# A change to a kernel

A Trainium2 kernel in Tile. Each change is traced through the code before it is run; then its result is given, and at the end why.

## The kernel

This version passes the check below. Parts that the changes do not touch are left out, as marked.

~~~python
import math
from contextlib import ExitStack
import concourse.bass as bass
import concourse.tile as tile
from concourse import mybir
from concourse._compat import with_exitstack
from concourse.bass import ds, ts
from concourse.masks import make_identity
F32 = mybir.dt.float32
I32 = mybir.dt.int32
AF = mybir.ActivationFunctionType
ALU = mybir.AluOpType
AX = mybir.AxisListType
PSUM = bass.MemoryType.PSUM
P = 128
NH = 16
DH = 8
EPS = 1e-5
PATH = [(3, 0), (3, 1), (0, 1), (0, 2), (1, 2), (3, 2)]
PAIR_AT = [1, 2, 6, 7, 11, 12]
BORDERS = {(0, 0): (1, 1), (0, 1): (0, 0), (1, 0): (3, 3), (1, 1): (2, 0), (2, 1): (4, 2)}
@with_exitstack
# ... lines 23 to 42 left out
):
    nc = tc.nc
    B, L, D = x.shape
    M, C = ctx_768.shape[1:]
    R, _, E = Wg.shape
    F = W1.shape[2]
    NF = F // P
    BB = 4
    NB = B // BB
    TB = BB * L
# ... lines 53 to 61 left out
        def __getattr__(self, name):
            f = getattr(nc.gpsimd, name)
            return lambda *a, **kw: tc.keep_in_program_order(f(*a, **kw))
    gp = Pinned()
    const = ctx.enter_context(tc.tile_pool(name="const", bufs=1))
    keep = ctx.enter_context(tc.tile_pool(name="keep", bufs=1))
    work = ctx.enter_context(tc.tile_pool(name="work", bufs=2))
    small = ctx.enter_context(tc.tile_pool(name="small", bufs=3))
    p_m = ctx.enter_context(tc.tile_pool(name="p_m", bufs=2, space=PSUM))
    scope = ExitStack()
    p_tr = scope.enter_context(tc.tile_pool(name="p_tr", bufs=2, space=PSUM))
    p_sc = scope.enter_context(tc.tile_pool(name="p_sc", bufs=2, space=PSUM))
    def banks2(name):
        return p_sc.tile([P, 2, 512], F32, tag="sc", name=name)
    def bank_tr(name):
        return p_tr.tile([P, 512], F32, tag="tr", name=name)
    def bank(name):
        return p_m.tile([P, 512], F32, tag="m", name=name)
    x_sb = keep.tile([P, B, D], F32, name="x_sb")
    ctx_sb = keep.tile([M, B, C], F32, name="ctx_sb")
    wkv_n = const.tile([P, 2, C], F32, name="wkv_n")
    wq_n = const.tile([D, D], F32, name="wq_n")
    cols_n = const.tile([E * NF, P], F32, name="cols_n")
    bqc = const.tile([P, 1], F32, name="bqc")
    wkT = const.tile([C + 1, D], F32, name="wkT")
    wvT = const.tile([C + 1, D], F32, name="wvT")
    nc.scalar.dma_start(wkv_n, Wkv.rearrange("(t p) c -> p t c", p=P))
    wg_sb = const.tile([D, R, E], F32, name="wg_sb")
# ... lines 90 to 94 left out
    ident = const.tile([P, P], F32, name="ident")
# ... lines 96 to 108 left out
    NROW = R * E + 2
    row_n = const.tile([1, NROW], F32, name="row_n")
# ... lines 111 to 115 left out
    bo_row = const.tile([1, D], F32, name="bo_row")
    nc.sync.dma_start(bo_row, bo.rearrange("(o d) -> o d", o=1))
    wo_n = const.tile([D, D], F32, name="wo_n")
    nc.sync.dma_start(wo_n, Wo)
    blk = const.tile([P, 2 * D], F32, name="blk")
    zero = const.tile([P, P], F32, name="zero")
    nc.vector.memset(zero, 0.0)
    ones = const.tile([1, P], F32, name="ones")
    nc.vector.memset(ones, 1.0)
    half = const.tile([P, BB], F32, name="half")
    nc.vector.memset(half, -0.5)
    HG = 4
    NG = NH // HG
    GW = HG * DH
    hmask = const.tile([P, HG], F32, name="hmask")
    NHALF = 2
    NT = B // NHALF
    NP = len(PATH)
    CW, ID, RW = 2 * D, 2 * D + E, 2 * D + 8
    rows = [keep.tile([P, NT, RW], F32, name=f"rows{i}") for i in range(NHALF)]
    hot = [keep.tile([P, P], F32, name=f"hot{i}") for i in range(NHALF)]
    GR = 32
    NR = P // GR
    cws = [keep.tile([P, P], F32, name=f"cws{i}") for i in range(NHALF)]
    def row(b, lo, n):
        return rows[b // NT][:, b % NT, lo : lo + n]
    akeep = ctx.enter_context(tc.tile_pool(name="akeep", bufs=1))
    MP = P // 2
    MR = M - MP
    HR = NH // 2
    HP = HG // 2
    vm = [akeep.tile([P, BB, HP * (D + 2 * DH)], F32, name=f"vm{i}") for i in range(2)]
    vr = [akeep.tile([HR * MR, BB, D], F32, name=f"vr{i}") for i in range(2)]
    nc.vector.memset(vm[0], 0.0)
    CT = 2 * MP + HR * MR
    ctxT = [akeep.tile([C + 1, BB, CT], F32, name=f"ctxT{i}") for i in range(2)]
    ctx0 = akeep.tile([C + 1, BB, M], F32, name="ctx0")
    gp.memset(ctx0[C : C + 1, :, :], 1.0)
    one = akeep.tile([P, HP, GW], F32, name="one")
# ... lines 155 to 158 left out
    one_r = akeep.tile([HR * MR, D], F32, name="one_r")
    def fill_left():
        gp.memset(one_r, 1.0)
        for base, sign in ((0, 1), (MR - 1, -1)):
            gp.affine_select(
                out=one_r, in_=one_r, compare_op=ALU.is_ge, fill=0.0, base=base,
                pattern=[[0, 2], [-sign * MR, HR], [0, DH]], channel_multiplier=sign,
            )
    wg_rows = const.tile([P, R, E, D], F32, name="wg_rows")
    W_2, W_B, WW = F, F + NF * D, F + NF * D + NF
    wall = const.tile([P, E, WW], F32, name="wall")
    dram = ctx.enter_context(tc.tile_pool(name="dram", bufs=1, space=bass.MemoryType.DRAM))
    wg_turned = dram.tile([R * E, D], F32, name="wg_turned")
    def load_experts():
        nc.sync.dma_start(wall[:, :, 0:W_2], W1.rearrange("e d f -> d e f"))
        for e in range(E):
            nc.sync.dma_start(
                wall[:, e, W_2:W_B].rearrange("p (c d) -> p c d", d=D),
                W2[e].rearrange("(c p) d -> p c d", p=P),
            )
        for g in range(NR):
            for t in range(2):
                at = g * GR + t * E
                nc.sync.dma_start(blk[at : at + E, ts(t, D)], b2)
    class Norm:
        def __init__(self, n, tag):
            self.mv = small.tile([P, n, 2], F32, tag=f"mv{tag}", name=f"mv{tag}")
            self.rstd = small.tile([P, n], F32, tag=f"rstd{tag}", name=f"rstd{tag}")
            self.n = n
        def stats(self, i, row):
            st = small.tile([P, 6], F32, tag="st", name="st")
            nc.vector.bn_stats(st, row)
            nc.vector.bn_aggr(self.mv[:, i, :], st)
        def scale(self):
            nc.vector.tensor_scalar(self.rstd, self.mv[:, :, 1], EPS, None, ALU.add)
            gp.tensor_tensor(self.rstd, self.rstd, half[:, 0 : self.n], ALU.pow)
        def apply(self, i, dst, row, eng):
            eng.tensor_scalar(
                dst, row, self.mv[:, i, 0:1], self.rstd[:, i : i + 1], ALU.subtract, ALU.mult
            )
    awork = ctx.enter_context(tc.tile_pool(name="awork", bufs=2))
    class SumNorm(Norm):
        def stats(self, i, row):
            mean, sq = self.mv[:, i, 0:1], self.mv[:, i, 1:2]
            junk = awork.tile([P, D], F32, tag="summed", name="summed")
            nc.scalar.activation(junk, row, AF.Identity, scale=1.0 / D, accum_out=mean)
            junk = awork.tile([P, D], F32, tag="summed", name="summed")
            nc.scalar.activation(junk, row, AF.Square, bias=mean, scale=-1.0, accum_out=sq)
        def scale(self):
            gp.tensor_scalar(self.rstd, self.mv[:, :, 1], 1.0 / D, EPS, ALU.mult, ALU.add)
            gp.tensor_tensor(self.rstd, self.rstd, half[:, 0 : self.n], ALU.pow)
    def mm(*args, **kw):
        nc.tensor.matmul(*args, **kw)
    def tp(*args):
        nc.tensor.transpose(*args)
    rows_b = const.tile([P, NROW], F32, name="rows_b")
    bo_b = const.tile([P, D], F32, name="bo_b")
    woT = const.tile([D, D], F32, name="woT")
    tg = const.tile([P, 2], F32, name="tg")
    NX = 6
    NPT = NP * NT
    NK = NPT + NP + 2 * NX
    num_p = const.tile([P, NT], I32, name="num_p")
    num = const.tile([P, NT], F32, name="num")
    edge = const.tile([P, 2, NT], F32, name="edge")
    tie = const.tile([P, E, E], F32, name="tie")
    steps_e = const.tile([P, 2, NP], F32, name="steps_e")
    below = const.tile([P, P], F32, name="below")
    ones_pp = const.tile([P, P], F32, name="ones_pp")
    before = const.tile([P, NK], F32, name="before")
    def routing_constants():
# ... lines 230 to 236 left out
        num_i = const.tile([P, NT], I32, name="num_i")
        g.iota(num_i, pattern=[[1, NT]], base=0, channel_multiplier=0)
        g.tensor_copy(num, num_i)
        edge_i = const.tile([P, 2, NT], I32, name="edge_i")
# ... lines 241 to 260 left out
        keys = const.tile([P, P], F32, name="keys")
        k3 = keys.rearrange("p (c t) -> p c t", t=NT)
        for at in range(E * E):
# ... lines 264 to 270 left out
        cols_k = const.tile([P, NK], F32, name="cols_k")
# ... lines 272 to 285 left out
        key_p = const.tile([P, 1], F32, name="key_p")
        nc.vector.tensor_reduce(key_p, keys, AX.X, ALU.add)
        nc.vector.tensor_scalar(before, cols_k, key_p, None, ALU.is_gt)
    curp = ctx.enter_context(tc.tile_pool(name="curp", bufs=2))
    sorted_rows = [dram.tile([NT * P, RW], F32, name=f"sorted{i}") for i in range(NHALF)]
    GATE_1, GATE_2 = 5, 10
    lgs, plans, loads = {}, {}, {}
    def after(ins, other, why):
        tc.add_manual_dep(
            ins.ins, other.ins.name,
            mybir.DependencyInfo(mybir.DependencyClass.Sync, mybir.DependencyReason.DATA),
            reason=why,
        )
    def advance(steps, n=None):
        while n is None or n > 0:
            try:
                next(steps)
            except StopIteration:
                return
            if n is not None:
                n -= 1
    def turn_rows(h, g, dst, ring=bank):
        ps = ring("ps_c")
        for j in range(BB):
            tp(ps[:, ts(j, P)], rows[h][:, g * BB + j, 0:D], ident)
        nc.scalar.copy(dst, ps)
    def turn_logits(h, g, ring=bank):
        gT = curp.tile([D, TB], F32, tag="gT", name="gT")
        turn_rows(h, g, gT, ring)
        return gT
    def logits(r, gT, ps=None):
        if ps is None:
            ps = bank("ps_lg")
        for j in range(BB):
            mm(ps[:, ts(j, E)], gT[:, ts(j, P)], wg_sb[:, r, :], start=True, stop=True)
        return ps
    def add_bg(h, r, g, ps):
        if g == 0:
            lgs[h] = small.tile([P, NT, E], F32, tag="lg", name="lg")
        nc.vector.tensor_tensor(
            lgs[h][:, ts(g, BB), :],
            ps[:, : BB * E].rearrange("p (t e) -> p t e", e=E),
            rows_b[:, ts(r, E)].unsqueeze(1).to_broadcast([P, BB, E]),
            ALU.add,
        )
    prods = {}
    def multiply(h, r, t, behind=None):
        prods[h, t] = work.tile([P, E, D], F32, tag="lp", name="lp", bufs=4)
        ins = gp.tensor_tensor(
            prods[h, t], rows[h][:, t, 0:D].unsqueeze(1).to_broadcast([P, E, D]), wg_rows[:, r],
            ALU.mult,
        )
        if behind is not None:
            after(ins, behind, "one tile for each piece of work")
    def sum_up(h, t):
        if h not in lgs:
            lgs[h] = small.tile([P, NT, E], F32, tag="lg", name="lg")
        nc.vector.tensor_reduce(lgs[h][:, t, :], prods.pop((h, t)), AX.X, ALU.add)
    def add_bg_all(h, r):
        nc.vector.tensor_tensor(
            lgs[h], lgs[h], rows_b[:, ts(r, E)].unsqueeze(1).to_broadcast([P, NT, E]), ALU.add
        )
    def gate(h, eng=nc.vector):
        lg = lgs.pop(h)
        n = NT
        d = small.tile([P, n, E, E], F32, tag="d", name="d")
# ... lines 352 to 361 left out
        top = small.tile([P, n, E], F32, tag="rank", name="rank")
# ... lines 363 to 374 left out
        mx = small.tile([P, n, 1], F32, tag="gmx", name="gmx")
# ... lines 376 to 379 left out
        dm = small.tile([P, n, E], F32, tag="dm", name="dm")
        nc.vector.tensor_tensor(dm, top, lg, ALU.mult)
        yield
        d2 = small.tile([P, n, 1], F32, tag="d2", name="d2")
# ... lines 384 to 393 left out
    def count(h):
        ps = bank("ps_n")
        mm(ps[:, :P], hot[h], ones_pp, start=True, stop=True)
        cnt = small.tile([P, P], F32, tag="cnt", name="cnt")
        nc.scalar.copy(cnt, ps[:, :P])
        return cnt
    def pairs_of(tile):
        return tile[:, NT:].rearrange("p (i n) -> p i n", i=3)[:, :, 0 : 2 * NT]
    def route(h, cnt):
        ps = bank("ps_pos")
        mm(ps[:, :NK], cnt, before, start=True, stop=False)
        mm(
            ps[:, :NPT].rearrange("p (i n) -> p i n", i=3), below, pairs_of(hot[h]),
            start=False, stop=True,
        )
        return ps
    def places(h, ps):
        pm = small.tile([P, NP, NT], F32, tag="pm", name="pm")
# ... lines 412 to 417 left out
        pos = small.tile([P, NT], F32, tag="pos", name="pos")
        nc.vector.tensor_reduce(pos, pm.rearrange("p c t -> p t c"), AX.X, ALU.add)
        pos_i = small.tile([P, NT], I32, tag="pos_i", name="pos_i")
        nc.vector.tensor_scalar(pos_i, pos, 4.0, None, ALU.mult)
        start = small.tile([P, NP + 2 * NX], F32, tag="start", name="start")
        nc.vector.tensor_copy(start, ps[:, NPT:NK])
        return pos_i, start
    def scatter(h, pos_i, t, done, behind):
        ins = nc.gpsimd.indirect_dma_start(
            out=sorted_rows[h],
            out_offset=bass.IndirectOffsetOnAxis(ap=pos_i[:, t : t + 1], axis=0),
            in_=rows[h][:, t, :],
            in_offset=None,
        )
        for other in done:
            tc.declare_no_dep(ins.ins, other.ins.name, reason="rows of their own")
        for ld in loads.get(h, []):
            after(ins, ld, "the rows before were loaded")
        if behind is not None:
            after(ins, behind, "one store for each piece of work")
        done.append(ins)
    def load(h, done):
        loads[h] = []
        for g in range(NT // BB):
            ins = nc.sync.dma_start(
                rows[h][:, ts(g, BB), :],
                sorted_rows[h].rearrange("(t p) w -> p t w", p=P)[:, ts(g, BB), :],
            )
            for st in done:
                after(ins, st, "all rows were stored")
            loads[h].append(ins)
    def plan(h, start):
        v = nc.vector
        n_e = 2 * NT
        nums = small.tile([P, n_e + NX], F32, tag="nums", name="nums")
        z = small.tile([P, NT, NP], F32, tag="z", name="z")
# ... lines 454 to 458 left out
        z2 = small.tile([P, NT, 2, NP], F32, tag="z2", name="z2")
# ... lines 460 to 468 left out
        y = small.tile([P, NX, NT - 1], F32, tag="y", name="y")
# ... lines 470 to 476 left out
        nums_i = small.tile([1, n_e + NX], I32, tag="nums_i", name="nums_i")
        v.tensor_copy(nums_i, nums[0:1, :])
        yield
        act = small.tile([P, 2, NX], F32, tag="act", name="act")
# ... lines 481 to 486 left out
        sel = small.tile([P, n_e, E], F32, tag="sel", name="sel")
# ... lines 488 to 492 left out
        selx = small.tile([P, NX, NT], F32, tag="selx", name="selx")
# ... lines 494 to 503 left out
    def take(h):
        return curp.tile([D, NT * P], F32, tag="curT", name="curT")
    def turn_half(h, g, c):
        turn_rows(h, g, c[:, ts(g, TB)])
    def turn_weights2(h):
        ps = bank("ps_cw")
        tp(ps[:, :P], cws[h], ident)
        cwT = curp.tile([P, P], F32, tag="cwT", name="cwT")
        nc.scalar.copy(cwT, ps[:, :P])
        return cwT
    def biases(cwT):
        pss = []
        for g, ps in enumerate((
            p_h.tile([P, 512], F32, tag="h", name="ps_bh"),
            p_y.tile([P, 512], F32, tag="y", name="ps_by"),
            bank("ps_b2"),
            bank("ps_b2"),
        )):
            at = slice(g * GR, (g + 1) * GR)
            mm(ps[:, : 2 * D], cwT[at, :], blk[at, :], start=True, stop=True)
            pss.append(ps)
        return pss
    def add_biases(h, g, pss):
        at = rows[h][:, ts(g, 2), 0:D]
        nc.vector.tensor_tensor(
            at, at, pss[g][:, : 2 * D].rearrange("p (t d) -> p t d", d=D), ALU.add
        )
    def keep_weights(h):
        nc.vector.tensor_copy(
            cws[h].rearrange("p (g c) -> p g c", c=GR)[:, :, 0 : 2 * E]
            .rearrange("p g (t e) -> p g t e", e=E),
            rows[h][:, :, CW:ID].rearrange("p (g t) e -> p g t e", t=2),
        )
    def piece_weights(h, sel, selx):
        cw = rows[h][:, :, CW:ID]
        w = small.tile([P, NT, 2, E], F32, tag="pw", name="pw")
# ... lines 540 to 543 left out
        pw = small.tile([P, 2 * NT], F32, tag="pws", name="pws")
        nc.vector.tensor_reduce(pw, w.rearrange("p t k e -> p (t k) e"), AX.X, ALU.add)
        wx = small.tile([P, 3, 2, NT], F32, tag="pwx", name="pwx")
# ... lines 547 to 551 left out
        pwx = small.tile([P, NX], F32, tag="pwxs", name="pwxs")
        nc.vector.tensor_reduce(pwx, wx.rearrange("p i j t -> p (i j) t"), AX.X, ALU.add)
        return pw, pwx
    def warm(n):
        ps = banks2("ps_warm")
        for _ in range(n):
            mm(ps[:, 0, :P], zero, zero, start=True, stop=True)
    junk = const.tile([1, 1], F32, name="junk")
    nc.scalar.copy(junk, zero[0:1, 0:1])
    wqT = const.tile([D, D], F32, name="wqT")
    def warm_tr(n):
        ps = bank_tr("ps_warm")
        for _ in range(n):
            mm(ps[:, :P], zero, zero, start=True, stop=True)
    def turn_wkv():
        ps = bank("ps_wkv")
        for t in range(2):
            tp(ps[:C, ts(t, P)], wkv_n[:, t, :], ident)
        for t, w in ((0, wkT), (1, wvT)):
            nc.vector.tensor_copy(
                w[0:C, :].rearrange("c (h d) -> c h d", d=DH),
                ps[:C, : 2 * D].rearrange("c (h t d) -> c t h d", t=2, d=DH)[:, t],
            )
    def turn_wq():
        ps = bank_tr("ps_wq")
        tp(ps[:, :P], wq_n, ident)
        nc.scalar.copy(wqT, ps[:, :P])
    kT = akeep.tile([D, B, M], F32, name="kT")
    qT = [akeep.tile([D, TB], F32, name=f"qT{i}") for i in range(NB)]
    norms = {}
    def norm_of(table, kind, b, n):
        norm = kind(n, f"{n}{kind.__name__[0]}")
        for j in range(n):
            table[b + j] = norm, j
    def stats_x(b):
        norm, j = norms[b]
        norm.stats(j, x_sb[:, b, :])
    def norm_x(b, eng):
        norm, j = norms[b]
        norm.apply(j, row(b, 0, D), x_sb[:, b, :], eng)
    def turn_ctx(i):
        ps = bank("ps_ct")
        for j in range(BB):
            tp(ps[:C, ts(j, M)], ctx_sb[:, i * BB + j, :], ident[:M, :M])
        if i == 0:
            nc.scalar.copy(ctx0[0:C, :, :].rearrange("c b m -> c (b m)"), ps[:C, : BB * M])
        else:
            spread_ctx(
                ctxT[i % 2][0:C, :, :], ps[:C, : BB * M].rearrange("c (b m) -> c b m", m=M)
            )
    def spread_ctx(dst, src):
        for lo, n, m0, m1 in ((0, 2, 0, MP), (2 * MP, HR, MP, M)):
            nc.scalar.copy(
                dst[:, :, lo : lo + n * (m1 - m0)].rearrange("c b (n m) -> c b n m", n=n),
                src[:, :, m0:m1].unsqueeze(2).to_broadcast([src.shape[0], BB, n, m1 - m0]),
            )
    def keys(i):
        ps = bank("ps_k")
        mm(
            ps[:, : BB * M].rearrange("d (b m) -> d b m", m=M), wkT,
            ctxT[i % 2][:, :, MP : MP + M] if i else ctx0, start=True, stop=True,
        )
        nc.scalar.copy(kT[:, ts(i, BB), :].rearrange("d b m -> d (b m)"), ps[:, : BB * M])
    xnTs = {}
    def turn_x(i, lo=0, hi=BB):
        ps = bank("ps_xt")
        for j in range(lo, hi):
            tp(ps[:, ts(j, P)], row(i * BB + j, 0, D), ident)
        at = slice(lo * P, hi * P)
        xnTs[i] = awork.tile([P, TB], F32, tag="xnT", name="xnT")
        nc.scalar.copy(xnTs[i][:, at], ps[:, at])
    def queries(i, lo=0, hi=BB):
        ps = bank("ps_q")
        at = slice(lo * P, hi * P)
        mm(ps[:, at], wqT, xnTs.pop(i)[:, at], start=True, stop=True)
        nc.scalar.activation(qT[i][:, at], ps[:, at], AF.Identity, bias=bqc)
    pss_v = {}
    def values(i, done=True):
        ps = pss_v[i] = bank("ps_v")
        for j in range(BB):
            mm(ps[:, ts(j, D)], ctxT[i % 2][:, j, 0 : 2 * MP], wvT, start=True, stop=True)
        if done:
            for j in range(BB):
                values_done(i, j, nc.scalar.copy)
    def values_done(i, j, copy):
        for k in range(2):
            copy(
                vm[i % 2][ts(k, MP), j, :]
                .rearrange("m (j n) -> m j n", j=HP)[:, :, k * DH : k * DH + D]
                .rearrange("m j (g n) -> m j g n", g=NG)[:, :, :, 0:DH],
                pss_v[i][ts(k, MP), ts(j, D)]
                .rearrange("m (g j k d) -> m k j g d", g=NG, j=HP, k=2)[:, k],
            )
    def values_left(i):
        ps = bank("ps_vr")
        for j in range(BB):
            mm(
                ps[: HR * MR, ts(j, D)], ctxT[i % 2][:, j, 2 * MP : CT], wvT,
                start=True, stop=True,
            )
        v = ps[: HR * MR, :].rearrange("m (b d) -> m b d", d=D)
        if i == 0:
            return v
        left = awork.tile([HR * MR, BB, D], F32, tag="left", name="left", bufs=1)
        nc.scalar.copy(left, v)
        values_left_done(i, left, gp)
    def values_left_done(i, v, eng):
        eng.tensor_tensor(
            vr[i % 2], v, one_r.unsqueeze(1).to_broadcast([HR * MR, BB, D]), ALU.mult
        )
    def spread_keys(b, eng=gp):
        km = awork.tile([D, HG, M], F32, tag="km", name="km")
        eng.tensor_tensor(
            km,
            kT[:, b, :].unsqueeze(1).to_broadcast([D, HG, M]),
            hmask.unsqueeze(2).to_broadcast([D, HG, M]),
            ALU.mult,
        )
        return km
    beats = []
    def scores(b, km):
        q = qT[b // BB][:, ts(b % BB, L)]
        scs = []
        for u in range(2):
            sc = banks2("sc")
            for g in range(2):
                at = slice((2 * u + g) * GW, (2 * u + g + 1) * GW)
                mm(
                    sc[:, g, : HG * M],
                    q[at, :],
                    km[at, :, :].rearrange("d h m -> d (h m)"),
                    start=True,
                    stop=True,
                )
            scs.append(sc)
        return scs
    def weights(scs, then=None):
        ex = awork.tile([P, NH * M], F32, tag="ex", name="ex")
        left = ex[:, NH * MP :].rearrange("l (h m) -> l h m", m=MR)
        d = awork.tile([P, NH, M], F32, tag="d", name="d", bufs=1)
        for u, sc in enumerate(scs):
            sv = sc[:, :, : HG * M].rearrange("l g (h m) -> l g h m", m=M)
            mx = small.tile([P, 2, HG], F32, tag="mx", name="mx")
            beats.append(nc.vector.tensor_reduce(mx, sv, AX.X, ALU.max))
            if u and then:
                then()
            nc.vector.tensor_tensor(
                d[:, ts(u, HR), :].rearrange("l (g h) m -> l g h m", h=HG),
                sv,
                mx.unsqueeze(3).to_broadcast([P, 2, HG, M]),
                ALU.subtract,
            )
            nc.scalar.activation(
                ex[:, ts(u, HR * MP)].rearrange("l (h m) -> l h m", m=MP),
                d[:, ts(u, HR), 0:MP], AF.Exp, scale=1.0 / math.sqrt(DH),
            )
        nc.scalar.activation(left, d[:, :, MP:M], AF.Exp, scale=1.0 / math.sqrt(DH))
        return ex
    def turn_weights(ex, exT, u):
        ps = bank_tr("ps_tr")
        if u < 2:
            for j in range(HR // 2):
                tp(ps[:, ts(j, L)], ex[:, ts(u * HR // 2 + j, 2 * MP)], ident)
            nc.scalar.copy(exT[:, ts(u, TB)], ps)
        else:
            for j in range(2):
                at = NH * MP + j * HR * MR
                tp(ps[: HR * MR, ts(j, L)], ex[:, at : at + HR * MR], ident)
            nc.scalar.copy(exT[: HR * MR, 2 * TB :], ps[: HR * MR, : 2 * L])
    def attend(b, exT):
        ps = bank("ps_av")
        i, j = b // BB % 2, b % BB
        for w in range(2):
            for k in range(HP + 1):
                for g in range(NG):
                    at = slice(g * GW, (g + 1) * GW)
                    if k < HP:
                        v = vm[i][:, j, k * D + g * GW : k * D + (g + 1) * GW]
                        weights, lo = one[:, k, :] if w == 0 else v, (g * HP + k) * L
                        moving = exT[:, lo : lo + L]
                    else:
                        weights = one_r[:, at] if w == 0 else vr[i][:, j, at]
                        lo = 2 * TB + g // 2 * L
                        moving = exT[: HR * MR, lo : lo + L]
                    mm(ps[at, ts(w, L)], weights, moving, start=(k == 0), stop=(k == HP))
        return ps
    def over_sums(ps):
        rs = awork.tile([D, L], F32, tag="rs", name="rs")
        nc.vector.reciprocal(rs, ps[:, 0:L])
        oT = awork.tile([D, L], F32, tag="oT", name="oT")
        beats.append(nc.vector.tensor_tensor(oT, ps[:, ts(1, L)], rs, ALU.mult))
        return oT
    def put_out(b, oT, bank):
        ps = bank("ps_o")
        mm(ps[:, :D], oT, woT, start=True, stop=True)
        nc.vector.scalar_tensor_tensor(
            row(b, D, D), ps[:, :D], tg[:, 0:1], x_sb[:, b, :],
            ALU.mult, ALU.add,
        )
    norms0 = Norm(1, "b"), Norm(1, "c"), Norm(BB - 2, "d")
    norms0[0].stats(0, x_sb[:, 0, :])
    norms0[0].scale()
    nc.vector.tensor_reduce(
        hmask, ident.rearrange("p (g k d) -> p k g d", k=HG, d=DH), AX.XY, ALU.add
    )
    fill_left()
    warm(6)
    norms0[0].apply(0, row(0, 0, D), x_sb[:, 0, :], nc.vector)
    turn_wkv()
    turn_ctx(0)
    warm_tr(1)
    turn_wq()
    turn_x(0, 0, 1)
    warm_tr(2)
    norms0[1].stats(0, x_sb[:, 1, :])
    norms0[1].scale()
    keys(0)
    warm_tr(1)
    queries(0, 0, 1)
    warm_tr(3)
    for j in range(2, BB):
        norms0[2].stats(j - 2, x_sb[:, j, :])
    norms0[2].scale()
    kms = {0: spread_keys(0, nc.vector), 1: spread_keys(1)}
    norms0[1].apply(0, row(1, 0, D), x_sb[:, 1, :], nc.vector)
    scs = scores(0, kms.pop(0))
    spread_ctx(ctxT[0], ctx0)
    turn_x(0, 1, 2)
    warm_tr(2)
    queries(0, 1, 2)
    values(0, False)
    left0 = values_left(0)
    warm_tr(3)
    ex = {0: weights(scs, lambda: values_done(0, 0, nc.scalar.copy))}
    values_left_done(0, left0, nc.vector)
    for j in range(1, BB):
        values_done(0, j, nc.vector.tensor_copy)
    for j in range(2, BB):
        norms0[2].apply(j - 2, row(j, 0, D), x_sb[:, j, :], gp)
    gp.memset(ctxT[1][C : C + 1, :, :], 1.0)
    gp.memset(blk, 0.0)
    load_experts()
    wgT = const.tile([R * E, D], F32, name="wgT")
    spread = {}
    def spread_rows():
        ps = spread[0] = bank_tr("ps_rows")
        mm(ps[:, :NROW], ones, row_n, start=True, stop=True)
        mm(ps[:, ts(1, D)], ones, bo_row, start=True, stop=True)
        tp(ps[:, 32 : 32 + E * NF], cols_n, ident[: E * NF, : E * NF])
        tp(ps[:, ts(2, D)], wo_n, ident)
        tp(ps[: R * E, ts(3, D)], wg_sb.rearrange("d r e -> d (r e)"), ident)
    def rows_done():
        ps = spread.pop(0)
        nc.vector.tensor_copy(rows_b, ps[:, :NROW])
        nc.scalar.activation(tg, rows_b[:, R * E : NROW], AF.Tanh)
# ... lines 807 to 812 left out
        )
        gp.tensor_scalar(bo_b, bo_b, tg[:, 0:1], None, ALU.mult)
        nc.sync.dma_start(wg_turned, wgT)
        nc.sync.dma_start(
            wg_rows.rearrange("p r e d -> p (r e) d"), wg_turned.unsqueeze(0).to_broadcast([P, R * E, D])
        )
    def residual(i):
        gp.tensor_tensor(
            x_sb[:, ts(i, BB), :], x_sb[:, ts(i, BB), :],
            bo_b.unsqueeze(1).to_broadcast([P, BB, D]), ALU.add,
        )
    norms1 = {}
    def stats_x1(b):
        norm, j = norms1[b]
        norm.stats(j, row(b, D, D))
        if j == norm.n - 1:
            norm.scale()
    def norm_x1(b, eng):
        norm, j = norms1[b]
        norm.apply(j, row(b, 0, D), row(b, D, D), eng)
    for b, kind, n in (
        (0, SumNorm, 4), (4, Norm, 3), (7, Norm, 1), (8, SumNorm, 4), (12, SumNorm, 2), (14, Norm, 2)
    ):
        norm_of(norms1, kind, b, n)
    for b, kind, n in ((4, Norm, 2), (6, SumNorm, 2), (8, Norm, 4), (12, SumNorm, 4)):
        norm_of(norms, kind, b, n)
    by_sums = [b for b in range(B) if type(norms1[b][0]) is SumNorm]
    extra = {b: [] for b in range(B)}
    early = {b: [] for b in range(B)}
    amid = {b: [] for b in range(B)}
    behind = {b: [] for b in range(B)}
    amid_exp = {b: [] for b in range(B)}
    constants = routing_constants()
    def spread_more():
        kms[3] = spread_keys(3)
    extra[0] += [
        lambda: turn_x(0, 2, BB), lambda: turn_ctx(1), spread_rows, lambda: queries(0, 2, BB)
    ]
    extra[1] += [lambda: keys(1)]
    amid[0] += [rows_done]
    behind[0] += [spread_more, lambda: residual(0)]
    amid[0] += [
        lambda: stats_x(6), lambda: stats_x(4), lambda: stats_x(5), lambda: norms[4][0].scale()
    ]
    behind[0] += [lambda: norm_x(4, gp), lambda: norm_x(5, gp)]
    extra[1] += [lambda: stats_x(7)]
    behind[1] += [lambda: norms[6][0].scale(), lambda: norm_x(6, gp), lambda: norm_x(7, gp), lambda: gp.memset(vm[1], 0.0)]
    extra[2] += [lambda: values_left(1), lambda: turn_x(1)]
    amid[2] += [lambda: queries(1)]
    extra[3] += [lambda: values(1)]
    behind[1] += [lambda: advance(constants, 1)]
    early[2] += [lambda: advance(constants, 2)]
    for b in (2, 5, 6):
        behind[b] += [lambda: advance(constants, 1)]
    for b, j in ((1, 8), (2, 9), (2, 10), (3, 11)):
        behind[b] += [lambda j=j: stats_x(j)]
    for b, j in ((6, 12), (7, 13), (8, 14), (8, 15)):
        amid_exp[b] += [lambda j=j: stats_x(j)]
    for i in range(2, NB):
        b = (i - 1) * BB
        at = b + i - 2
        behind[at - 1] += [
            lambda b=b: norms[b + BB][0].scale(), lambda b=b: norm_x(b + BB, gp),
            lambda b=b: norm_x(b + BB + 1, gp),
        ]
        early[at] += [lambda b=b: norm_x(b + BB + 2, gp), lambda b=b: norm_x(b + BB + 3, gp)]
        extra[b] += [lambda i=i: turn_ctx(i)]
        extra[b + 1] += [lambda i=i: keys(i), lambda i=i: values_left(i)]
        early[b + 2] += [lambda i=i: turn_x(i)]
        extra[b + 2] += [lambda i=i: queries(i)]
        extra[b + 3] += [lambda i=i: values(i)]
    for i in range(1, NB):
        extra[i * BB - 1] += [lambda i=i: residual(i)]
    for b in by_sums:
        if b < 13:
            amid_exp[b + 2] += [lambda b=b: stats_x1(b)]
    for b, js in ((5, (0, 1)), (6, (2, 3)), (7, (4, 5, 6))):
        behind[b] += [lambda j=j: norm_x1(j, gp) for j in js]
    behind[8] += [lambda: norm_x1(7, nc.vector)]
    early[B - 1] += [lambda j=j: norm_x1(j, gp) for j in range(8, 12)]
    first, stores = {}, []
    def turned0(g):
        first["gT"] = turn_logits(0, g)
    def logits0(g):
        first["lg"] = logits(0, first["gT"])
    def logits0_done(g):
        add_bg(0, 0, g, first["lg"])
    def gate0():
        first["gate"] = gate(0, gp)
        advance(first["gate"], GATE_1)
    def counted0():
        first["cnt"] = count(0)
    def routed0():
        first["ps"] = route(0, first["cnt"])
    def placed0():
        first["pos"], start = places(0, first["ps"])
        first["plan"] = plan(0, start)
    def stored0(t):
        scatter(0, first["pos"], t, stores, beats[-1])
    early[7] += [lambda: turned0(0)]
    behind[7] += [lambda: logits0(0), lambda: logits0_done(0)]
    extra[9] += [lambda: turned0(1)]
    amid[9] += [lambda: logits0(1), lambda: logits0_done(1)]
    behind[9] += [gate0]
    behind[10] += [counted0, lambda: advance(first["gate"], GATE_2 - GATE_1)]
    extra[11] += [lambda: advance(first["gate"], 1)]
    behind[11] += [lambda: advance(first["gate"]), routed0, placed0, lambda: stored0(0)]
    stores_at = {(12, 0): 1, (12, 1): 2, (12, 2): 3, (13, 0): 4, (13, 1): 5, (13, 2): 6, (14, 0): 7}
    for b in range(12, 15):
        behind[b] += [lambda: advance(first["plan"], 5)]
    def number(nums_i, i, n, top):
        return nc.values_load_multi_w_load_instructions(
            nums_i[0:1, i : i + n], engines=[mybir.EngineType.DVE], min_val=0, max_val=top,
            skip_runtime_bounds_check_because="a sum of at most one number in that range",
        )[1]
# ... lines 928 to 931 left out
    NU = len(units)
    AHEAD = 4
    state = {}
    pieces = {}
    def bring(p, i):
        h = p % NHALF
        kind, k = units[i]
        c, nums_i = state[p]["c"], state[p]["nums"]
        if kind == "tile":
            (e,) = number(nums_i, k, 1, E - 1)
            wb = work.tile([P, WW], F32, tag="wb", name="wb", bufs=AHEAD + 1)
# ... lines 943 to 945 left out
        else:
            (t,) = number(nums_i, 2 * NT + 2 * k[0] + k[1], 1, NT - 1)
            wb = wall[:, k[0] + k[1], :]
            moving = work.tile([D, P], F32, tag="cx", name="cx", bufs=len(BORDERS))
# ... lines 950 to 955 left out
    def begin():
        advance(first["plan"])
        sel, selx, nums_i = plans.pop(0)
        state[0] = {"c": take(0), "nums": nums_i, "sel": (sel, selx)}
        for i in range(2):
            bring(0, i)
    def begin_more():
        for i in range(2, AHEAD):
            bring(0, i)
        add_bg(1, 0, 0, first["lg1"])
    extra[B - 1] += [begin]
    behind[B - 1] += [begin_more]
    o = {}
    for b in range(B):
        if b + 2 < B and b + 2 not in kms:
            kms[b + 2] = spread_keys(b + 2)
        exT = awork.tile([P, 2 * TB + 2 * L], F32, tag="exT", name="exT")
        turn_weights(ex[b], exT, 0)
        for f in early[b]:
            f()
        if b + 1 < B:
            scs = scores(b + 1, kms.pop(b + 1))
        turn_weights(ex[b], exT, 1)
        turn_weights(ex.pop(b), exT, 2)
        for f in extra[b]:
            f()
        def put_before(b=b):
            if b:
                put_out(b - 1, o.pop(b - 1), bank_tr)
            for f in amid_exp[b]:
                f()
        if b + 1 < B:
            ex[b + 1] = weights(scs, put_before)
        else:
            put_before()
        if b and b - 1 not in by_sums:
            stats_x1(b - 1)
        ps_av = attend(b, exT)
        if b == B - 1:
            nc.scalar.activation(junk, zero[0:1, 0:1], AF.Gelu_apprx_tanh)
            stats_x1(13)
            gT1 = turn_logits(1, 0, bank_tr)
            turn_half(0, 0, state[0]["c"])
            first["lg1"] = logits(0, gT1, banks2("ps_lg")[:, 0, :])
            for j in (12, 13):
                norm_x1(j, gp)
        for f in amid[b]:
            f()
        o[b] = over_sums(ps_av)
        for f in behind[b]:
            f()
        n = len(beats)
        for k in range(3):
            if (b, k) in stores_at:
# ... lines 1010 to 1013 left out
    p_h = ctx.enter_context(tc.tile_pool(name="p_h", bufs=3, space=PSUM))
    p_y = ctx.enter_context(tc.tile_pool(name="p_y", bufs=3, space=PSUM))
    out_rows = out.rearrange("b l d -> (b l) d")
    stored = []
    def first_layer(pc):
        wb, moving, at = pc
        ps = p_h.tile([P, 512], F32, tag="h", name="ps_h")
        hT = work.tile([P, NF, P], F32, tag="hT", name="hT", bufs=4)
        for fc in range(NF):
            mm(ps[:, ts(fc, P)], wb[:, ts(fc, P)], moving, start=True, stop=True)
        for fc in range(NF):
            nc.scalar.activation(
                hT[:, fc, :], ps[:, ts(fc, P)], AF.Gelu_apprx_tanh,
                bias=wb[:, W_B + fc : W_B + fc + 1],
            )
        return hT
    def second_layer(pc, hT, w):
        wb, moving, at = pc
        y = p_y.tile([P, 512], F32, tag="y", name="ps_y")[:, 0:D]
        for fc in range(NF):
            mm(
                y, hT[:, fc, :], wb[:, W_2 + fc * D : W_2 + (fc + 1) * D],
                start=(fc == 0), stop=(fc == NF - 1),
            )
        return nc.vector.scalar_tensor_tensor(at, y, w, at, ALU.mult, ALU.add)
    def gated(h, t):
        res = work.tile([P, D], F32, tag="res", name="res", bufs=4)
        nc.vector.scalar_tensor_tensor(
            res, rows[h][:, t, 0:D], tg[:, 1:2], rows[h][:, t, D : 2 * D], ALU.mult, ALU.add
        )
        return res
    def finish(h, t, id_i, res=None):
        if res is None:
            res = gated(h, t)
        ins = nc.gpsimd.indirect_dma_start(
            out=out_rows,
            out_offset=bass.IndirectOffsetOnAxis(ap=id_i[:, t : t + 1], axis=0),
            in_=res,
            in_offset=None,
        )
        for other in stored:
            tc.declare_no_dep(ins.ins, other.ins.name, reason="rows of their own")
        stored.append(ins)
    late = []
    sums = []
    def phase(p, first_mid=()):
# ... lines 1060 to 1064 left out
        for i, f in enumerate(first_mid):
            mid[i].append(f)
        if r == R - 1:
            id_i = small.tile([P, NT], I32, tag="id_i", name="id_i")
            nc.vector.tensor_copy(id_i, rows[h][:, :, ID])
        def at(where, i):
            def put(f):
                where[i].append(f)
                return f
            return put
        at(mid, 0 if p else 1)(lambda: turn_half(h, 1, state[p]["c"]))
        @at(mid, 6)
        def _():
            v["cwT"] = turn_weights2(h)
        @at(mid, 10)
        def _():
            v["pss"] = biases(v["cwT"])
            add_biases(h, 0, v["pss"])
            add_biases(h, 1, v["pss"])
        at(mid, 11)(lambda: add_biases(h, 2, v["pss"]))
        at(mid, 12)(lambda: add_biases(h, 3, v["pss"]))
        if ro < R:
            s = 1
            if p:
                @at(post, 0)
                def _():
                    multiply(o, ro, NT - 1)
                    if (o, NT - 2) in prods:
                        sum_up(o, NT - 2)
                @at(post, s)
                def _():
                    sum_up(o, NT - 1)
                    add_bg_all(o, ro)
                    v["gate"] = gate(o)
                    advance(v["gate"], GATE_1)
            else:
                @at(mid, s)
                def _():
                    v["gT"] = turn_logits(o, 1)
                @at(mid, s + 1)
                def _():
                    v["lg"] = logits(ro, v["gT"])
                @at(post, s + 1)
                def _():
                    add_bg(o, ro, 1, v["lg"])
                    v["gate"] = gate(o)
                    advance(v["gate"], GATE_1)
            at(post, s + 2)(lambda: advance(v["gate"], GATE_2 - GATE_1))
            at(post, s + 3)(lambda: advance(v["gate"]))
            @at(mid, s + 3)
            def _():
                v["cnt"] = count(o)
            @at(mid, s + 4)
            def _():
                v["pos"] = route(o, v["cnt"])
            @at(post, s + 4)
            def _():
                v["pos_i"], start = places(o, v["pos"])
                v["done"] = []
                scatter(o, v["pos_i"], 0, v["done"], None)
                v["plan"] = plan(o, start)
            for t in range(1, NT):
                @at(post, s + 4 + t)
                def _(t=t):
                    scatter(o, v["pos_i"], t, v["done"], sums[-1])
                    if t == NT - 1:
                        load(o, v["done"])
            for i in range(s + 6, s + 12):
                at(post, i)(lambda: advance(v["plan"], 2))
            @at(post, s + 12)
            def _():
                advance(v["plan"])
                state[p + 1] = {"c": take(o), "nums": plans[o][2]}
            at(mid, NU - 2)(lambda: turn_half(o, 0, state[p + 1]["c"]))
            @at(post, NU - 1)
            def _():
                sel, selx, _ = plans.pop(o)
                state[p + 1]["w"] = piece_weights(o, sel, selx)
                keep_weights(o)
        if r < R - 1:
            if p:
# ... lines 1146 to 1148 left out
                ):
                    at(post, i)(lambda t=t: multiply(h, r + 1, t))
                    at(post, k)(lambda t=t: sum_up(h, t))
            else:
                for t in range(NT - 1):
                    at(post, 13 + t)(lambda t=t: multiply(h, r + 1, t))
                    if t < NT - 2:
                        at(post, 15 + t)(lambda t=t: sum_up(h, t))
        for i, u in enumerate(units):
            pc = pieces.pop((p, i))
            hT = first_layer(pc)
            for f in mid[i]:
                f()
            while late:
                late.pop()()
            for f in post[i]:
                f()
# ... lines 1166 to 1168 left out
            def second(pc=pc, hT=hT, i=i, kind=u[0], k=u[1]):
                if kind == "border":
                    k = 2 * k[0] + k[1]
                w = state[p]["w"][kind == "border"][:, k : k + 1]
                if i == NU - 1 and r == R - 1:
                    second_layer((pc[0], pc[1], v["res"]), hT, v["w"])
                    finish(h, NT - 1, id_i, v["res"])
                    return
                sums.append(second_layer(pc, hT, w))
                if r == R - 1:
                    n = i - NT - len(BORDERS)
                    done = {-1: 0, 0: 1, 1: 4, 2: 2, 3: 5, 4: 3, 5: 6}
                    if n in done:
                        finish(h, done[n], id_i)
                    elif i == NU - 2:
                        v["res"] = gated(h, NT - 1)
                        v["w"] = small.tile([P, 1], F32, tag="wl", name="wl")
# ... lines 1186 to 1190 left out
    def put_last():
        put_out(B - 1, o.pop(B - 1), bank)
        stats_x1(B - 1)
        state[0]["w"] = piece_weights(0, *state[0].pop("sel"))
        keep_weights(0)
    def norm_last():
        for b in (14, 15):
            norm_x1(b, nc.vector)
# ... lines 1199 to 1202 left out
_INS = [
# ... lines 1204 to 1207 left out
_OUTS = [((16, 128, 128), "float32")]
def kernel(**inputs):
# ... lines 1210 to 1216 left out
    for name in _INS:
        a = _np.ascontiguousarray(inputs[name])
        arrays[f"in_{name}_dram"] = a
        args.append(nc.dram_tensor(f"in_{name}_dram", a.shape, _mybir.dt.from_np(a.dtype), kind="ExternalInput").ap())
    for i, (shape, dtype) in enumerate(_OUTS):
        dt = _mybir.dt.from_np(_np.dtype(dtype))
        args.append(nc.dram_tensor(f"out_{i}_dram", shape, dt, kind="ExternalOutput").ap())
# ... lines 1224 to 1229 left out
~~~

## The check

Each version is built for the chip and then run in the instruction-level simulator with its race detector on. The run must end, and the outputs must be finite and agree with the reference within bounds. A version can fail by a data race, a semaphore race, a deadlock, NaN or inf, wrong values, a read of memory that it has not written, or a refusal by the build. The simulator fills memory that was never written with NaN and refuses most reads of bytes that still belong to an earlier tile. Tile gives a tile its slot at its first write; tiles of one tag take their slots in the order in which the code first writes them, while other ready work may be reordered; a deadlock over slots is found when the kernel is built. The race detector takes semaphore waits and drains, with what follows from them, as order. Queue order serves between TensorE's matmuls and transposes, except in the row-tile case below; on another engine it does not order a compute instruction's write after an earlier compute instruction's read, whatever the distance. It also counts as data races, when nothing orders them, two engines on one PSUM bank and 32-partition quadrant, reads included; two matmuls from different row tiles of one tiling mode into one bank and quadrant; and two Pool instructions in which different Q7 cores both read or both write the same 16 partitions, the cores being counted from each operand's start partition. A wait on an engine's compute instruction covers its earlier compute instructions. Most reads of SBUF or PSUM bytes last written under another tensor's name are refused, padding included.

## Change 1, to the kernel above

~~~diff
--- before.py
+++ after.py
@@ -580,7 +580,7 @@
     qT = [akeep.tile([D, TB], F32, name=f"qT{i}") for i in range(NB)]
     norms = {}
     def norm_of(table, kind, b, n):
-        norm = kind(n, f"{n}{kind.__name__[0]}")
+        norm = kind(n, f"{len(table)}_{b}")
         for j in range(n):
             table[b + j] = norm, j
     def stats_x(b):
@@ -589,29 +589,32 @@
     def norm_x(b, eng):
         norm, j = norms[b]
         norm.apply(j, row(b, 0, D), x_sb[:, b, :], eng)
-    def turn_ctx(i):
+    def turn_ctx(i, put=None):
         ps = bank("ps_ct")
         for j in range(BB):
             tp(ps[:C, ts(j, M)], ctx_sb[:, i * BB + j, :], ident[:M, :M])
+        src = ps[:C, : BB * M].rearrange("c (b m) -> c b m", m=M)
         if i == 0:
-            nc.scalar.copy(ctx0[0:C, :, :].rearrange("c b m -> c (b m)"), ps[:C, : BB * M])
+            nc.scalar.copy(ctx0[0:C, :, :], src)
+        elif put:
+            put(lambda: spread_ctx(ctxT[i % 2][0:C, :, :], src))
         else:
-            spread_ctx(
-                ctxT[i % 2][0:C, :, :], ps[:C, : BB * M].rearrange("c (b m) -> c b m", m=M)
-            )
+            spread_ctx(ctxT[i % 2][0:C, :, :], src)
     def spread_ctx(dst, src):
         for lo, n, m0, m1 in ((0, 2, 0, MP), (2 * MP, HR, MP, M)):
             nc.scalar.copy(
                 dst[:, :, lo : lo + n * (m1 - m0)].rearrange("c b (n m) -> c b n m", n=n),
                 src[:, :, m0:m1].unsqueeze(2).to_broadcast([src.shape[0], BB, n, m1 - m0]),
             )
-    def keys(i):
+    def keys(i, put=None):
         ps = bank("ps_k")
         mm(
             ps[:, : BB * M].rearrange("d (b m) -> d b m", m=M), wkT,
             ctxT[i % 2][:, :, MP : MP + M] if i else ctx0, start=True, stop=True,
         )
-        nc.scalar.copy(kT[:, ts(i, BB), :].rearrange("d b m -> d (b m)"), ps[:, : BB * M])
+        def done():
+            nc.scalar.copy(kT[:, ts(i, BB), :].rearrange("d b m -> d (b m)"), ps[:, : BB * M])
+        put(done) if put else done()
     xnTs = {}
     def turn_x(i, lo=0, hi=BB):
         ps = bank("ps_xt")
@@ -620,29 +623,32 @@
         at = slice(lo * P, hi * P)
         xnTs[i] = awork.tile([P, TB], F32, tag="xnT", name="xnT")
         nc.scalar.copy(xnTs[i][:, at], ps[:, at])
-    def queries(i, lo=0, hi=BB):
+    def queries(i, lo=0, hi=BB, put=None):
         ps = bank("ps_q")
         at = slice(lo * P, hi * P)
         mm(ps[:, at], wqT, xnTs.pop(i)[:, at], start=True, stop=True)
-        nc.scalar.activation(qT[i][:, at], ps[:, at], AF.Identity, bias=bqc)
+        def done():
+            nc.scalar.activation(qT[i][:, at], ps[:, at], AF.Identity, bias=bqc)
+        put(done) if put else done()
     pss_v = {}
-    def values(i, done=True):
+    def values(i, put=None):
         ps = pss_v[i] = bank("ps_v")
         for j in range(BB):
             mm(ps[:, ts(j, D)], ctxT[i % 2][:, j, 0 : 2 * MP], wvT, start=True, stop=True)
-        if done:
-            for j in range(BB):
-                values_done(i, j, nc.scalar.copy)
-    def values_done(i, j, copy):
-        for k in range(2):
-            copy(
-                vm[i % 2][ts(k, MP), j, :]
-                .rearrange("m (j n) -> m j n", j=HP)[:, :, k * DH : k * DH + D]
-                .rearrange("m j (g n) -> m j g n", g=NG)[:, :, :, 0:DH],
-                pss_v[i][ts(k, MP), ts(j, D)]
-                .rearrange("m (g j k d) -> m k j g d", g=NG, j=HP, k=2)[:, k],
-            )
-    def values_left(i):
+        if put:
+            put(lambda: values_done(i, nc.scalar.copy))
+    def values_done(i, copy):
+        src = pss_v.pop(i).rearrange("m (b g j k d) -> m j k b g d", b=BB, g=NG, j=HP, k=2)
+        dst = vm[i % 2].rearrange("m b (j n) -> m j b n", j=HP)
+        for j in range(HP):
+            for k in range(2):
+                at = ts(k, MP)
+                copy(
+                    dst[at, j, :, k * DH : k * DH + D]
+                    .rearrange("m b (g n) -> m b g n", g=NG)[:, :, :, 0:DH],
+                    src[at, j, k],
+                )
+    def values_left(i, put=None):
         ps = bank("ps_vr")
         for j in range(BB):
             mm(
@@ -652,9 +658,11 @@
         v = ps[: HR * MR, :].rearrange("m (b d) -> m b d", d=D)
         if i == 0:
             return v
-        left = awork.tile([HR * MR, BB, D], F32, tag="left", name="left", bufs=1)
-        nc.scalar.copy(left, v)
-        values_left_done(i, left, gp)
+        def done():
+            left = awork.tile([HR * MR, BB, D], F32, tag="left", name="left", bufs=1)
+            nc.scalar.copy(left, v)
+            values_left_done(i, left, gp)
+        put(done) if put else done()
     def values_left_done(i, v, eng):
         eng.tensor_tensor(
             vr[i % 2], v, one_r.unsqueeze(1).to_broadcast([HR * MR, BB, D]), ALU.mult
@@ -779,13 +787,12 @@
     turn_x(0, 1, 2)
     warm_tr(2)
     queries(0, 1, 2)
-    values(0, False)
+    values(0)
     left0 = values_left(0)
     warm_tr(3)
-    ex = {0: weights(scs, lambda: values_done(0, 0, nc.scalar.copy))}
+    ex = {0: weights(scs)}
     values_left_done(0, left0, nc.vector)
-    for j in range(1, BB):
-        values_done(0, j, nc.vector.tensor_copy)
+    values_done(0, nc.vector.tensor_copy)
     for j in range(2, BB):
         norms0[2].apply(j - 2, row(j, 0, D), x_sb[:, j, :], gp)
     gp.memset(ctxT[1][C : C + 1, :, :], 1.0)
@@ -831,10 +838,13 @@
         norm, j = norms1[b]
         norm.apply(j, row(b, 0, D), row(b, D, D), eng)
     for b, kind, n in (
-        (0, SumNorm, 4), (4, Norm, 3), (7, Norm, 1), (8, SumNorm, 4), (12, SumNorm, 2), (14, Norm, 2)
+        (0, SumNorm, 1), (1, Norm, 1), (2, SumNorm, 1), (3, Norm, 1), (4, Norm, 3), (7, Norm, 1),
+        (8, SumNorm, 4), (12, SumNorm, 2), (14, Norm, 2),
     ):
         norm_of(norms1, kind, b, n)
-    for b, kind, n in ((4, Norm, 2), (6, SumNorm, 2), (8, Norm, 4), (12, SumNorm, 4)):
+    for b, kind, n in (
+        (4, Norm, 2), (6, SumNorm, 2), (8, Norm, 4), (12, SumNorm, 2), (14, Norm, 2)
+    ):
         norm_of(norms, kind, b, n)
     by_sums = [b for b in range(B) if type(norms1[b][0]) is SumNorm]
     extra = {b: [] for b in range(B)}
@@ -859,33 +869,37 @@
     behind[1] += [lambda: norms[6][0].scale(), lambda: norm_x(6, gp), lambda: norm_x(7, gp), lambda: gp.memset(vm[1], 0.0)]
     extra[2] += [lambda: values_left(1), lambda: turn_x(1)]
     amid[2] += [lambda: queries(1)]
-    extra[3] += [lambda: values(1)]
+    copies = []
+    put = copies.append
+    extra[3] += [lambda: values(1, put)]
     behind[1] += [lambda: advance(constants, 1)]
     early[2] += [lambda: advance(constants, 2)]
-    for b in (2, 5, 6):
+    early[3] += [lambda: advance(constants, 1)]
+    for b in (5, 6):
         behind[b] += [lambda: advance(constants, 1)]
-    for b, j in ((1, 8), (2, 9), (2, 10), (3, 11)):
+    for b, j in ((1, 8), (2, 9), (2, 10), (3, 11), (6, 14), (7, 15)):
         behind[b] += [lambda j=j: stats_x(j)]
-    for b, j in ((6, 12), (7, 13), (8, 14), (8, 15)):
+    for b, j in ((6, 12), (8, 13)):
         amid_exp[b] += [lambda j=j: stats_x(j)]
     for i in range(2, NB):
         b = (i - 1) * BB
         at = b + i - 2
+        if i == NB - 1:
+            behind[at - 1] += [lambda b=b: norms[b + BB + 2][0].scale()]
         behind[at - 1] += [
             lambda b=b: norms[b + BB][0].scale(), lambda b=b: norm_x(b + BB, gp),
             lambda b=b: norm_x(b + BB + 1, gp),
         ]
         early[at] += [lambda b=b: norm_x(b + BB + 2, gp), lambda b=b: norm_x(b + BB + 3, gp)]
-        extra[b] += [lambda i=i: turn_ctx(i)]
-        extra[b + 1] += [lambda i=i: keys(i), lambda i=i: values_left(i)]
+        extra[b] += [lambda i=i: turn_ctx(i, put)]
+        extra[b + 1] += [lambda i=i: keys(i, put), lambda i=i: values_left(i, put)]
         early[b + 2] += [lambda i=i: turn_x(i)]
-        extra[b + 2] += [lambda i=i: queries(i)]
-        extra[b + 3] += [lambda i=i: values(i)]
+        extra[b + 2] += [lambda i=i: queries(i, put=put)]
+        extra[b + 3] += [lambda i=i: values(i, put)]
     for i in range(1, NB):
         extra[i * BB - 1] += [lambda i=i: residual(i)]
-    for b in by_sums:
-        if b < 13:
-            amid_exp[b + 2] += [lambda b=b: stats_x1(b)]
+    for b, at in ((0, 2), (2, 4), (8, 10), (9, 12), (10, 13), (11, 13), (12, 14)):
+        amid_exp[at] += [lambda b=b: stats_x1(b)]
     for b, js in ((5, (0, 1)), (6, (2, 3)), (7, (4, 5, 6))):
         behind[b] += [lambda j=j: norm_x1(j, gp) for j in js]
     behind[8] += [lambda: norm_x1(7, nc.vector)]
@@ -982,8 +996,9 @@
         def put_before(b=b):
             if b:
                 put_out(b - 1, o.pop(b - 1), bank_tr)
-            for f in amid_exp[b]:
+            for f in copies + amid_exp[b]:
                 f()
+            copies.clear()
         if b + 1 < B:
             ex[b + 1] = weights(scs, put_before)
         else:
~~~

### Trace

1. Hunks in order.
- `norm_of`: the tag becomes `f"{len(table)}_{b}"` in pool `small` (bufs=3).
- `turn_ctx`, `keys`, `queries`, `values`, `values_left`: an optional `put` postpones the evacuation of a `p_m` bank (tag "m", 2 slots). `turn_ctx(0)` copies 3-D to 3-D.
- `values_done`: one call per (j, k) over all four batches, and it pops `pss_v`.
- Prologue: `values(0)`, `weights(scs)` without `then`, then one vector `values_done(0, ...)`.
- `norms1` and `norms` tables are split differently.
- A `copies` list is added; one `constants` step moves from `behind[2]` to `early[3]`; `stats_x` for 12 to 15 and `stats_x1` move.
- `put_before` runs `copies + amid_exp[b]`, then clears `copies`.

2. Can two live norms share a tag? `norms1` gives 0_0, 1_1, 2_2, 3_3, 4_4, 7_7, 8_8, 12_12, 14_14. `norms` gives 0_4, 2_6, 4_8, 8_12, 10_14. All fourteen differ, and `norms0` keeps "b", "c", "d". Before, six tags (4S, 3N, 1N, 2S, 2N, 4N) served. Eight more pairs at 32 B and 3 slots add about 1.5 KiB per partition. The growth is small and the total cannot be formed, because E, F and C are not printed.

3. New indices of `values_done`. The bank holds 512 = 4·4·2·2·8 for (b g j k d). Old source: column j·128 + g·32 + j'·16 + k·8 + d; the new pattern yields the same column. `src[at, j, k]` leaves [64, 4, 4, 8] with free steps 128, 32, 1. The destination row is 2·(128+16) = 288 per batch; `dst[at, j, :, k*DH : k*DH+D]` is [64, 4, 128], and splitting it by g and taking 0:8 gives steps 288, 32, 1. Shapes agree, there are three free dims as before, start partitions are 0 and 64, and the dtype is fp32. The untouched columns stay zero from `memset(vm[0])` and `memset(vm[1])` (`behind[1]`). Reading PSUM from VectorE or ScalarE is legal.

4. `turn_ctx(0)`: `ctx0[0:C, :, :]` is [C, 4, M] and `src` is [C, 4, M], the same elements. Row C comes from the earlier memset.

5. Prologue: `values(0)` and `values_left(0)` hold both "m" slots. Does a third `bank()` come before they are read? Next come `warm_tr` (tag "tr"), `weights(scs)` (no bank), `values_left_done(0, left0, nc.vector)` and `values_done(0, nc.vector.tensor_copy)`. None does. `attend(0)` comes later, so `vm[0]` and `vr[0]` are filled first.

6. Closures: `put = copies.append` is set at function level before any lambda runs; the `put` in `phase` is local to `at`. `src`, `v`, `ps` and `i` are locals of each call. The later `for b, at in` does not disturb the earlier loop, whose lambdas bind `b=b`, `i=i`. In `put_before`, `copies + amid_exp[b]` is built once and then cleared, so no copy runs twice.

7. Postponed copies against their readers.
- i=2: `turn_ctx` in `extra[4]`, copy in block 4's `put_before`; `keys(2)` reads in `extra[5]`. The `kT` copy comes in block 5; `spread_keys(8)` runs at the head of block 6. The query copy is in block 6; `scores(8)` is in block 7. The values copy is in block 7 into `vm[0]`; `attend(7)` reads `vm[7//4%2]` = `vm[1]`, and `attend(8)` reads `vm[0]`. `vr[0]` is rewritten in block 5 while `attend(5)` uses `vr[1]`.
- i=3: blocks 8, 9, 10, 11; `spread_keys(12)` at block 10, `scores(12)` in 11, `attend(12)` after 11. `ctxT[1]` is rewritten in block 8; its last reader was `values(1)` in block 3.
- i=1: only `values(1, put)` is postponed, to block 3 into `vm[1]`; `attend(3)` reads `vm[0]`.
Every write is recorded before its reader.

8. The two "m" slots with postponed readers. Blocks 4, 6, 7, 8, 10 and 11 postpone one bank each. Block 5 postpones `ps_k` and `ps_vr`, and `attend(5)` asks for a bank only after `put_before`. Block 9 is different: `extra[9]` is `keys(3, put)`, `values_left(3, put)`, then `turned0(1)`, whose `bank("ps_c")` is a third tile first written before the code reaches either copy. Is this a deadlock? `ps_c` waits for the release of `ps_k`, hence for the ScalarE copy `kT[:, ts(3, BB)] <- ps`. By data, that copy needs only the `ps_k` matmul, which needs nothing from `ps_c`. The copy is a plain `nc.scalar` instruction, not one through `Pinned`; if nothing fixes ScalarE's order, the scheduler may take it as ready work while the transposes wait.

9. The second slot likewise: `ps_vr` is read by a scalar copy into `left` (bufs=1). Its previous tile is released by the Pool multiply of block 5. The new Pool multiply of block 9 is pinned after earlier Pool work, none of which between `extra[9]` and `put_before` reads `gT` or `ps_c`. `ps_av` then waits for a slot that frees without it. First writes keep code order: `ps_k`, `ps_vr`, `ps_c`, `ps_av`. No cycle is found.

10. First statistics. `stats_x(14)` in `behind[6]`, `stats_x(15)` in `behind[7]`, 12 in `amid_exp[6]`, 13 in `amid_exp[8]`. With NB=4 and i=3, b=8 and at=9, so `behind[8]` scales norms[14], then norms[12], then applies 12 and 13; `early[9]` applies 14 and 15. Both entries of each `mv` are written before. `residual(3)` changes `x_sb` only in `extra[11]`, after all applies. i=2 keeps `stats_x(11)` ahead of the scale in `behind[3]`.

11. Second statistics. `by_sums` is 0, 2, 8, 9, 10, 11, 12, 13. The list covers 0, 2 and 8 to 12; 13 is explicit in block 15. The in-loop line covers 1, 3, 4, 5, 6, 7 and 14, and `put_last` covers 15. Each block's x1 row is put out in the next block: 8 at 9 (read at 10), 11 at 12 (read at 13), 12 at 13 (read at 14). The n=4 norm of 8 to 11 scales at j=3 in block 13, before `norm_x1(8..11)` in `early[15]`. 0 and 1 are scaled in block 2, 2 and 3 in block 4, before `behind[5]` and `behind[6]`. All sixteen appear once. `half[:, 0:1]` fits n=1.

12. `routing_constants` is partly left out. Its steps keep their number and order (1, 2, 1, 1, 1), and the moved one goes just across a block boundary, still long before `routed0` in `behind[11]`. `rows_done`, `bring`, `gate` and `phase` are untouched.

13. Races: new orders run through tiles whose accesses Tile records, the two engines on one bank included; the edited lines remove no manual dependency. `beats` gains and loses nothing, so `stored0` and its `beats[-1]` stand.

14. Weighing: no printed line leads to a wrong value, an unwritten read or a race. The riskiest access is the first write of `ps_c` in block 9 with both "m" slots held by tiles whose readers are coded later. It closes on `put(done) if put else done()` holding an `nc.scalar.copy` that takes no data from `ps_c`. The remaining doubt is whether the build's scheduler handles that inversion, and SBUF space. The forecast is a pass.

Verdict before the run: it passes the check (chance of passing: 80 in 100).

### Result

The version deadlocked.

~~~text
DeadlockException: Deadlock detected!
Tile ps_c_1291 (needed by I-1292, InstMatmult from kernel.py::213) is waiting for a slot of tag 'm' of pool 'p_m' (bufs=2); all of that tag's slots are held by ps_k_1283, ps_vr_1285.
If the tiles on a line above must be live at the same time, raise bufs= for their tag or give some of them another tag.
  line 1239, in kernel: with _tile.TileContext(nc) as tc:
~~~

## Trying a fix

The message says that `ps_c_1291` waits for a slot of tag 'm' (bufs=2) held by `ps_k_1283` and `ps_vr_1285`. Only block 9 gives that order: `extra[9]` runs `keys(3, put)`, `values_left(3, put)`, then `turned0(1)`, whose `bank("ps_c")` is a third tile. The change set it off with `extra[b + 1] += [lambda i=i: keys(i, put), lambda i=i: values_left(i, put)]`: both readers now stand in `put_before`, behind the `ps_c` transposes and their `gT` copy. Step 8 relied on the scheduler taking a later copy first; the build found no such way out. One repair is to keep any third "m" tile out of the span from those calls to `put_before`. Moving `turned0(1)` to `early[9]` does so and keeps both copies postponed. In the other blocks the printed lines request no third bank in that span.

~~~diff
--- before.py
+++ after.py
@@ -926,5 +926,5 @@
     early[7] += [lambda: turned0(0)]
     behind[7] += [lambda: logits0(0), lambda: logits0_done(0)]
-    extra[9] += [lambda: turned0(1)]
+    early[9] += [lambda: turned0(1)]
     amid[9] += [lambda: logits0(1), lambda: logits0_done(1)]
     behind[9] += [gate0]
~~~

In `early[9]` the `gT` copy reads `ps_c` at once, before `ps_k` and `ps_vr` are written; `ps_av` follows their copies, as in block 5. Rows 4 to 7 are normalized by `behind[8]`, and `first["gT"]` is read only in `amid[9]`. No tile or byte is added. What remains is a second fault that the deadlock hid, such as a race in the many moved copies; this weighs little against a pass. Chance of passing: 84 in 100.

The patched version passed the check.

The run confirms that moving `turned0(1)` ahead of `keys(3, put)` and `values_left(3, put)` cures the deadlock; the hunks were not tested one by one, and the patched version was not run on a chip. It gives up the place of those transposes behind `scores(10)`. The forecast's "`first["gT"]` is read only in `amid[9]`" holds for the second half's tile alone; `behind[7]` reads the first half's. No other printed place needs the same mend.

## Why change 1 failed

The stated order of first writes and the message together support a rule to work by: where an engine keeps code order, it is not safe to code a tag's next first write ahead of the reads that would free every slot it could take, if those reads stand on that engine behind work that needs the new tile. Before change 1 both copies followed their matmuls at once, so the holders' readers always stood before `ps_c`. The printed data dependencies show no cycle, and the message does not say why the `kT` copy was not taken first; that part stays unproved.

On a chip. The build stops while the instructions are being ordered, so no program exists and nothing reaches a chip.

The trace in hindsight. Step 8 found the exact place and holders, then closed it with "the scheduler may take it as ready work while the transposes wait". Permission to reorder other ready work was taken as covering this ScalarE copy; nothing printed showed that it did. Step 9's "No cycle is found" and step 14's closure rest on the same assumption.

The count alone would have shown the danger: three first writes of tag "m" in `extra[9]`, two slots, and no reader of either holder until `put_before` runs `copies`.

Step 8's list of blocks that postpone one bank also leaves out block 3, where `values(1, put)` does so; step 7 has it. That omission is harmless, since no bank is requested there before the copies. Step 1 says that `stats_x` for 12 to 15 move, but `stats_x(12)` stays in `amid_exp[6]`; only 13, 14 and 15 move, which is harmless too. The tag count of fourteen in step 2 and the column arithmetic of step 3 hold on recount.

To carry over. When a change postpones the reads that free a pool's tiles, list that tag's first writes in code order; if one comes while `bufs` earlier tiles of that tag still have their reads coded after it, and those reads stand behind work that needs the new tile on an engine that keeps code order, as with `ps_c` in `extra[9]`, expect the build to report a deadlock rather than rely on the later copy being moved ahead.
